# A change to a kernel

A Trainium2 kernel in raw Bass. Each change is traced through the code before it is run; then its result is given, and at the end why.

## The inputs

From the reference program:

~~~python
kernel_name = 'mk_xattn_ffn_d1_seqx_r4_185b08'
~~~

The reference program's inputs, by name, type and shape:

~~~text
x: float32 [8, 512, 256]
ctx_1024: float32 [8, 512, 256]
fside_1xSxS2_0: float32 [1, 512, 512]
mask_BxS2_bk0: bool [8, 512]
L0_xattn_in_proj_w: float32 [768, 256]
L0_xattn_in_proj_b: float32 [768]
L0_xattn_out_proj_w: float32 [256, 256]
L0_xattn_out_proj_b: float32 [256]
L0_ffn_w_gate: float32 [704, 256]
L0_ffn_w_up: float32 [704, 256]
L0_ffn_w_down: float32 [256, 704]
~~~

## The kernel

This version passes the check below. Parts that the changes do not touch are left out, as marked.

~~~python
from contextlib import ExitStack
import concourse.bass as bass
from concourse import mybir
P = 128
F32 = mybir.dt.float32
F32R = mybir.dt.float32r
U32 = mybir.dt.uint32
U8 = mybir.dt.uint8
ALU = mybir.AluOpType
ACT = mybir.ActivationFunctionType
AX = mybir.AxisListType
H, D = 16, 16
BLOCK = 16
MASKED = -(2.0 ** 100)
BIG = 3.0e38
LN_EPS = 1e-5
MIN_SCALE = 1e-12
MAGIC = 1.5 * 2.0 ** 22
TIE_DOWN = 1.0 + 2.0 ** -22
def xattn_ffn(nc, x, ctx, bias, mask, w_in, b_in, w_out, b_out, w_gate, w_up, w_down, out):
    B, S, E = x.shape
    I = w_gate.shape[0]
    NT = S // P
    EC = E // P
    SC = S // P
    TILES = 32
    UNIT = 8
    ROWS = B * NT
    IC = -(-I // P)
    ILAST = I - (IC - 1) * P
    NXB, NHB = E // BLOCK, I // BLOCK
    SCALE = float(D) ** -0.5
# ... lines 33 to 36 left out
    bias_v = bias.rearrange("o (t p) s -> p (o t) s", p=P)
    cx = ExitStack()
    with cx:
        def sb(name, shape, dt=F32):
            return cx.enter_context(nc.sbuf_tensor(name, shape, dt))
        def sem(name):
            return cx.enter_context(nc.semaphore(name))
# ... lines 44 to 51 left out
        def cut(*shape):
            n = 1
            for s in shape:
                n *= s
            a = att[:, used[0]:used[0] + n]
            used[0] += n
            assert used[0] <= att.shape[1], used[0]
            names = "abcd"[:len(shape)]
            if len(shape) == 1:
                return a
            return a.rearrange(f"p ({' '.join(names)}) -> p {' '.join(names)}",
                               **{k: s for k, s in zip(names[1:], shape[1:])})
        prob = cut(4, S)
        probT = cut(2, 4, SC, 2 * P)
        bias_raw = cut(NT, S)
        bias_m = cut(NT, S)
        mask_neg = cut(S)
        xn = cut(NT, E)
# ... lines 70 to 82 left out
        bv_bc = cut(E)
        bo_bc = cut(E)
        w_nat = probT.rearrange("p a b c d -> p (a b c d)")[:, 0:8 * E].rearrange("p (c e) -> p c e", c=8)
        neg_max = sb("neg_max", [P, 4])
        parity = sb("parity", [P, 2])
        b_qk = sb("b_qk", [P, 4])
        parity4 = sb("parity4", [P, 2])
# ... lines 90 to 98 left out
        qh = sb("qh", [P, 2, S], F32R)
        ql = sb("ql", [P, 2, S], F32R)
        kh = sb("kh", [P, S], F32R)
        kl = sb("kl", [P, S], F32R)
        q_stack = [sb(f"q_stack{o}", [P, 4, 2, S], F32R) for o in range(EC)]
        k_stack = [sb(f"k_stack{o}", [P, 4, S], F32R) for o in range(EC)]
        used[0] = 0
        GU = 2 * I
        w_guT = cut(EC, GU)
        w_dnT = cut(IC, E)
        QW = 2 * IC * E + 2 * I
# ... lines 110 to 133 left out
        w_dn_nat = wq[:, 2 * IC * E:QW].rearrange("p (c n) -> p c n", c=2)
        psum = cx.enter_context(nc.psum_tensor("psum", [P, 8, 512], F32))
        ps_score, ps_T, ps_O, ps_misc = psum[:, 0:4, :], psum[:, 4:6, :], psum[:, 6, :], psum[:, 7, :]
        T_LAG = 5
        TAKE_LAG = 4
        ps_gu = psum[:, 0:3, :].rearrange("p b n -> p (b n)")
        ps_x, ps_h, ps_y = psum[:, 3, :], psum[:, 4:6, :].rearrange("p b n -> p (b n)"), psum[:, 6:8, :]
        x0_in, xrest_in, w_in_sem, ctx_in, mask_in, bias_in, small_in = (
            sem(n) for n in ("x0_in", "xrest_in", "w_in", "ctx_in", "mask_in", "bias_in", "small_in"))
        waited = sem("waited")
        const_step, ident_ready = sem("const_step"), sem("ident_ready")
        parity_ready, bq_ready, vpad_zero = sem("parity_ready"), sem("bq_ready"), sem("vpad_zero")
        wT_ready, wT_taken = sem("wT_ready"), sem("wT_taken")
        score_ready = sem("score_ready")
        biased = sem("biased")
        exp_ready = sem("exp_ready")
        T_ready = sem("T_ready")
# ... lines 151 to 153 left out
        tp_ready, tp_taken = sem("tp_ready"), sem("tp_taken")
        q_ready, q_taken = sem("q_ready"), sem("q_taken")
        k_ready, k_taken = sem("k_ready"), sem("k_taken")
        v_ready, v_taken = sem("v_ready"), sem("v_taken")
        r_ready, r_taken = sem("r_ready"), sem("r_taken")
        o_ready, o_taken = sem("o_ready"), sem("o_taken")
        q_high, q_low = sem("q_high"), sem("q_low")
        k_high, k_low = sem("k_high"), sem("k_low")
        stacked = [sem(f"stacked{o}") for o in range(EC)]
        bias_ready = sem("bias_ready")
# ... lines 164 to 186 left out
        def wait(eng, s, value):
            if isinstance(value, int) and value <= 0:
                return
            eng.wait_ge(s, value)
        def batches(eng, body):
            body(0)
            with eng.Fori(1, B - 1) as b:
                body(b)
            body(B - 1)
        def plain(eng):
            eng.sem_inc(waited, 1)
        def is_first(b):
            return isinstance(b, int) and b == 0
        def is_last(b):
            return isinstance(b, int) and b == B - 1
        def tile_of(j):
            u, jj = j // UNIT, j % UNIT
            return u, u // 2, u % 2, (u // 2) * 2 + jj // 4, jj % 4
        def row_tiles(n):
            return range(-2, 6), (6, ROWS - 2), range(ROWS - 2, ROWS + 4)
        def ffn_loop(eng, step):
            first, (lo, hi), last = row_tiles(0)
            for n in first:
                step(n, n % 2)
            with eng.Fori(lo // 2, hi // 2) as pair:
                step(pair * 2, 0)
                step(pair * 2 + 1, 1)
            for n in last:
                step(n, n % 2)
        def live(m):
            return not isinstance(m, int) or 0 <= m < ROWS
        def one(m):
            return bass.ds(m, 1)
        @block.sync
        def _(sp):
# ... lines 222 to 225 left out
            with nc.allow_non_contiguous_dma(reason="biases, 4 bytes a row"):
                sp.dma_start(b_qk[:, :], b_in[0:2 * E].rearrange("(c p) -> p c", p=P)).then_inc(small_in, 16)
            sp.dma_start(bv_bc, b_in[2 * E:3 * E].rearrange("(o e) -> o e", o=1).to_broadcast([P, E])).then_inc(small_in, 16)
            sp.dma_start(bo_bc, b_out.rearrange("(o e) -> o e", o=1).to_broadcast([P, E])).then_inc(small_in, 16)
            sp.dma_start(mask_u8[:, :], mask[0:1, :].to_broadcast([P, S])).then_inc(mask_in, 16)
            sp.dma_start(bias_raw[:, :, :], bias_v).then_inc(bias_in, 16)
            sp.dma_start(x1[:, NT:ROWS, :], x_v[:, NT:ROWS, :]).then_inc(xrest_in, 16)
            def stack(n_oct, o, n_tiles_free):
                wait(sp, k_low, n_oct)
                plain(sp)
                wait(sp, score_ready, n_tiles_free)
                plain(sp)
                for j in range(4):
                    rows = slice(32 * j, 32 * j + 32)
                    for k in range(4):
                        src = slice(32 * k, 32 * k + 32)
                        sp.dma_start(k_stack[o][rows, k, :].bitcast(F32), (kh, kh, kl, kl)[j][src, :].bitcast(F32)).then_inc(stacked[o], 16)
                        sp.dma_start(q_stack[o][rows, k, :, :].bitcast(F32), (qh, ql, qh, ql)[j][src, :, :].bitcast(F32)).then_inc(stacked[o], 16)
            stack(1, 0, 0)
            def body(b):
                if not is_last(b):
                    nb = b + 1
                    wait(sp, tp_ready, 4 * b + 4)
                    plain(sp)
                    sp.dma_start(ctx_n[:, :, :], ctx_v[:, one(nb)].rearrange("p o t e -> p (o t) e")).then_inc(ctx_in, 16)
                    wait(sp, maskneg_ready, b + 1)
                    plain(sp)
                    sp.dma_start(mask_u8[:, :], mask[one(nb), :].to_broadcast([P, S])).then_inc(mask_in, 16)
                stack(2 * b + 2, 1, b * 2 * TILES)
                if not is_last(b):
                    stack(2 * b + 3, 0, b * 2 * TILES + TILES)
            batches(sp, body)
            sp.wait_ge(oT_ready, 2 * B)
            sp.wait_ge(o_ready, 2 * B)
            for g, w in enumerate((w_gate, w_up)):
                if g == 0:
# ... lines 262 to 265 left out
            def step(n, par):
                m = n - 4
                if live(m):
                    wait(sp, fout_ready, m + 1)
                    plain(sp)
                    sp.dma_start(out_v[:, one(m), :].rearrange("p o e -> p (o e)"), f_out[:, par, :]).then_inc(stored[par], 16)
# ... lines 272 to 275 left out
        def _(pool):
# ... lines 277 to 283 left out
            def rstd_of(n_batch):
                pool.wait_ge(meanvar_ready, 4 * n_batch)
                pool.tensor_tensor(var_eps[:, :], mean_var[:, :, 1], eps_t[:, :], ALU.add).then_inc(vareps_step, 1)
                pool.wait_ge(vareps_step, n_batch)
                pool.tensor_tensor(rstd[:, :], var_eps[:, :], neg_half[:, :], ALU.pow).then_inc(rstd_ready, 1)
            def rstd2_of(b):
                pool.wait_ge(meanvar2_ready, 4 * (b + 1))
                pool.tensor_tensor(var_eps2[:, :], mean_var_b[:, :, 1], eps_t[:, :], ALU.add).then_inc(vareps2_step, 1)
                pool.wait_ge(vareps2_step, b + 1)
                pool.tensor_tensor(rstd2[:, bass.ds(b * NT, NT)], var_eps2[:, :], neg_half[:, :], ALU.pow).then_inc(rstd2_ready, 1)
                pool.wait_ge(rstd2_ready, b + 1)
            def add_bo(b):
                pool.wait_ge(xn_ready, 4 * (b + 1))
                rows = x1[:, bass.ds(b * NT, NT), :]
                pool.tensor_tensor(rows, rows, bo_bc.unsqueeze(1).to_broadcast([P, NT, E]), ALU.add).then_inc(xbo_ready, 1)
            def lows(n_oct):
                pool.wait_ge(q_high, n_oct)
                pool.tensor_tensor(ql[:, :, :], q32, qh[:, :, :].bitcast(F32), ALU.subtract).then_inc(q_low, 1)
                pool.wait_ge(k_high, n_oct)
                pool.tensor_tensor(kl[:, :], k32, kh[:, :].bitcast(F32), ALU.subtract).then_inc(k_low, 1)
            def bias_of(b, b_prev):
                pool.wait_ge(maskneg_ready, b + 1)
                for tt in range(NT):
                    if b_prev is not None:
                        pool.wait_ge(biased, b_prev * 2 * TILES + TILES + (tt // 2 * 2 + 1) * UNIT + (tt % 2) * 4 + 4)
                    pool.tensor_tensor(bias_m[:, tt, :], bias_raw[:, tt, :], mask_neg, ALU.add).then_inc(bias_ready, 1)
            rstd_of(1)
            pool.wait_ge(bias_in, 16)
            bias_of(0, None)
            lows(1)
            pool.wait_ge(small_in, 48)
            add_bo(0)
            def body(b):
                lows(2 * b + 2)
                if not is_last(b):
                    rstd_of(b + 2)
                    add_bo(b + 1)
                if not is_first(b):
                    rstd2_of(b - 1)
                if not is_last(b):
                    lows(2 * b + 3)
                    bias_of(b + 1, b)
            batches(pool, body)
            pool.wait_ge(oT_ready, 2 * B)
            pool.wait_ge(o_ready, 2 * B)
            for g in range(2):
                last = pool.memset(w_gu_nat[:, g, IC - 1, :], 0.0)
            last.then_inc(g_pad, 1)
            rstd2_of(B - 1)
            def fp4_round(y, t, ready, n_ready, done, n_step):
                pool.wait_ge(ready, n_ready)
                plain(pool)
                pool.tensor_scalar(t, t, 1.0, MAGIC, ALU.max, ALU.mult).then_inc(p_step, 1)
                pool.wait_ge(p_step, n_step + 1)
                pool.tensor_tensor(y, y, t, ALU.add).then_inc(p_step, 1)
                pool.wait_ge(p_step, n_step + 2)
                return pool.tensor_tensor(y, y, t, ALU.subtract).then_inc(done, 1)
# ... lines 341 to 346 left out
                def steps(m_x, m_h):
                    mx = min(max(m_x, 0), ROWS) if isinstance(m_x, int) else m_x
                    mh = min(max(m_h, 0), ROWS) if isinstance(m_h, int) else m_h
                    return mx * 3 + mh * 2 + base
# ... lines 351 to 363 left out
        def _(act):
            def maskneg(b):
                act.wait_ge(mask_in, 16 * (b + 1))
                wait(act, bias_ready, 4 * b)
                act.activation(mask_neg, mask_u8[:, :], ACT.Copy, scale=MASKED).then_inc(maskneg_ready, 1)
            def take_T(bp, i):
                act.wait_ge(tp_ready, 4 * bp + i + 1)
                dst = (xnT, ctxT)[i // 2][:, i % 2, :]
                act.activation(dst, psum[:, 4 + i, :] if is_first(bp) else ps_misc, ACT.Copy).then_inc(tp_taken, 1)
            def take_q(n, o):
                act.wait_ge(q_ready, n + 1)
                wait(act, q_low, n)
                for r in range(2):
                    last = act.activation(q32[:, r, :], ps_misc, ACT.Identity, bias=b_q4[:, o, r:r + 1],
                                          scale=parity4[:, r:r + 1])
                last.then_inc(q_taken, 1)
            def take_k(n, o):
                act.wait_ge(k_ready, n + 1)
                wait(act, k_low, n)
                act.activation(k32, ps_misc, ACT.Identity, bias=b_qk[:, EC + o:EC + o + 1]).then_inc(k_taken, 1)
# ... lines 384 to 391 left out
            def period(b, o):
                first, last = is_first(b), is_last(b)
                n = 2 * b + o
                t0 = n * TILES
                for j in range(TILES):
                    u, half, r, tt, k = tile_of(j)
                    jj = j % UNIT
                    slot = j % 4
                    act.wait_ge(biased, t0 + j + 1)
                    act.activation(prob[:, slot, :], prob[:, slot, :], ACT.Exp, bias=neg_max[:, slot:slot + 1], scale=-1.0,
                                   accum_out=row_sum[:, o, tt * 8 + 2 * k + r:tt * 8 + 2 * k + r + 1]).then_inc(exp_ready, 1)
                    take_prob(b, o, j - TAKE_LAG, t0 + j - TAKE_LAG)
                    if (u, jj) == (0, 1) and (o == 0 or not last):
                        take_q(n + 1, 1 - o)
                    if (u, jj) == (0, 4) and (o == 0 or not last):
                        take_k(n + 1, 1 - o)
                    if (u, jj) == (1, 1) and not (first and o == 0):
                        take_r(n - 1)
                    if o == 0 and not last:
                        if (u, jj) in ((2, 0), (2, 5), (2, 7), (3, 2)):
                            take_T(b + 1, ((2, 0), (2, 5), (2, 7), (3, 2)).index((u, jj)))
                    if o == 1 and not last and (u, jj) == (1, 3):
                        maskneg(b + 1)
            def take_prob(b, o, j, i):
                if j % 2 == 0 or (isinstance(i, int) and i < 0):
                    return
                jm = j % TILES
                u, half, r, tt, k = tile_of(jm)
                act.wait_ge(T_ready, i + 1)
                units = (i - jm % UNIT) // UNIT if isinstance(i, int) else (2 * b + o) * 4 + (j - jm) // UNIT + u
                wait(act, pv_ready, units - 1)
                act.activation(probT[:, u % 2, k, :, (tt % 2) * P:(tt % 2) * P + P],
                               ps_T[:, 1, :].rearrange("p (c t) -> p c t", c=SC), ACT.Copy).then_inc(T_odd, 1)
            def take_r(n):
                act.wait_ge(r_ready, n + 1)
                wait(act, oT_ready, n)
                act.activation(inv_T, ps_misc, ACT.Copy).then_inc(r_taken, 1)
            def body(b):
                period(b, 0)
                period(b, 1)
# ... lines 432 to 461 left out
        def _(dve):
            def layernorm_stats(bp):
                wait(dve, rstd_ready, bp)
                plain(dve)
                for tt in range(NT):
                    dve.bn_stats(stats[:, tt, :], x1[:, one(bp * NT + tt), :].rearrange("p o e -> p (o e)")).then_inc(stats_step, 1)
                for tt in range(NT):
                    dve.wait_ge(stats_step, bp * NT + tt + 1)
                    plain(dve)
                    dve.bn_aggr(mean_var[:, tt, :], stats[:, tt, :]).then_inc(meanvar_ready, 1)
            def layernorm_apply(bp):
                dve.wait_ge(rstd_ready, bp + 1)
                dve.wait_ge(meanvar_ready, 4 * bp + 4)
                wait(dve, tp_ready, 4 * bp)
                for tt in range(NT):
                    dve.tensor_scalar(xn[:, tt, :], x1[:, one(bp * NT + tt), :].rearrange("p o e -> p (o e)"), mean_var[:, tt, 0:1],
                                      rstd[:, tt:tt + 1], ALU.subtract, ALU.mult).then_inc(xn_ready, 1)
            def highs(n, o_prev, n_stacked):
                dve.wait_ge(q_taken, n + 1)
                wait(dve, stacked[o_prev], n_stacked)
                dve.tensor_copy(qh[:, :, :], q32).then_inc(q_high, 1)
                dve.wait_ge(k_taken, n + 1)
                dve.tensor_copy(kh[:, :], k32).then_inc(k_high, 1)
            def take_v(n, o):
                dve.wait_ge(v_ready, n + 1)
                wait(dve, pv_ready, 4 * (n - 1))
                src = ps_misc.rearrange("p (c k r d) -> p r c k d", c=SC, r=2, d=D)
                bv = bv_bc[:, o * P:(o + 1) * P].rearrange("p (k r d) -> p r k d", r=2, d=D)
                dst = vpad[:, o].rearrange("p c (k r) m -> p r c k m", r=2)
                for r in range(2):
                    last = dve.tensor_tensor(dst[:, r, :, :, r * D:(r + 1) * D], src[:, r],
                                             bv[:, r].unsqueeze(1).to_broadcast([P, SC, 4, D]), ALU.add)
                last.then_inc(v_taken, 1)
            def inverse_sums(n, o):
                dve.wait_ge(exp_ready, (n + 1) * TILES)
                dve.reciprocal(inv_sum, row_sum[:, o, :]).then_inc(inv_step, 1)
                dve.wait_ge(inv_step, n + 1)
                wait(dve, r_ready, n)
                dve.tensor_copy(inv_exp.rearrange("p t h d -> p (t h) d"),
                                inv_sum.unsqueeze(2).to_broadcast([P, NT * 8, D])).then_inc(inv_ready, 1)
            def normalise(n, o):
                dve.wait_ge(r_taken, n + 1)
                dve.wait_ge(pv_ready, 4 * (n + 1))
                dve.tensor_tensor(oT[:, o, :], ps_O, inv_T, ALU.mult).then_inc(oT_ready, 1)
            def take_out(b, i, src):
                dve.wait_ge(o_ready, 2 * b + i + 1)
                dve.wait_ge(xbo_ready, b + 1)
                rows = x1[:, bass.ds(b * NT + 2 * i, 2), :].rearrange("p t e -> p (t e)")
                dve.tensor_tensor(rows, src, rows, ALU.add).then_inc(o_taken, 1)
                dve.wait_ge(o_taken, 2 * b + i + 1)
                plain(dve)
                for s in range(2):
                    dve.bn_stats(stats2[:, s, :], x1[:, one(b * NT + 2 * i + s), :].rearrange("p o e -> p (o e)")).then_inc(stats2_step, 1)
                for s in range(2):
                    dve.wait_ge(stats2_step, 4 * b + 2 * i + s + 1)
                    plain(dve)
                    dve.bn_aggr(mean_var_b[:, 2 * i + s, :], stats2[:, s, :]).then_inc(meanvar2_ready, 1)
                if i == 1:
                    dve.wait_ge(meanvar2_ready, 4 * (b + 1))
                    dve.tensor_copy(mean_var2[:, bass.ds(b * NT, NT), :], mean_var_b[:, :, :]).then_inc(mv2_copied, 1)
            def take_prob(b, o, j, i):
                if j % 2 == 1 or (isinstance(i, int) and i < 0):
                    return
                jm = j % TILES
                u, half, r, tt, k = tile_of(jm)
                dve.wait_ge(T_ready, i + 1)
                units = (i - jm % UNIT) // UNIT if isinstance(i, int) else (2 * b + o) * 4 + (j - jm) // UNIT + u
                wait(dve, pv_ready, units - 1)
                dve.tensor_copy(probT[:, u % 2, k, :, (tt % 2) * P:(tt % 2) * P + P],
                                ps_T[:, 0, :].rearrange("p (c t) -> p c t", c=SC)).then_inc(T_even, 1)
# ... lines 532 to 541 left out
            last.then_inc(bq_ready, 1)
            dve.wait_ge(x0_in, 16)
            layernorm_stats(0)
            dve.wait_ge(wT_ready, 1)
            dve.tensor_copy(w_inT.rearrange("p c e -> p (c e)"), psum[:, 0:3, :].rearrange("p b n -> p (b n)")).then_inc(wT_taken, 1)
            layernorm_apply(0)
            highs(0, 0, 0)
            dve.wait_ge(vpad_zero, 1)
            take_v(0, 0)
            dve.wait_ge(xrest_in, 16)
            def period(b, o):
                first, last = is_first(b), is_last(b)
                n = 2 * b + o
                t0 = n * TILES
                for j in range(TILES):
                    u, half, r, tt, k = tile_of(j)
                    jj = j % UNIT
                    slot = j % 4
                    dve.wait_ge(score_ready, t0 + j + 1)
                    dve.wait_ge(bias_ready, 4 * b + tt + 1)
                    wait(dve, T_ready, t0 + j - 3)
                    plain(dve)
                    dve.tensor_tensor_reduce(out=prob[:, slot, :], in0=ps_score[:, j % 4, :], in1=bias_m[:, tt, :], scale=-1.0,
                                             scalar=BIG, op0=ALU.add, op1=ALU.min,
                                             accum_out=neg_max[:, slot:slot + 1]).then_inc(biased, 1)
                    take_prob(b, o, j - TAKE_LAG, t0 + j - TAKE_LAG)
                    if (u, jj) == (0, 6) and (o == 0 or not last):
                        highs(n + 1, o, 512 * (b + 1))
                    if (u, jj) == (0, 4) and not (first and o == 0):
                        inverse_sums(n - 1, 1 - o)
                    if (u, jj) == (1, 3) and not (first and o == 0):
                        normalise(n - 1, 1 - o)
                    if (u, jj) == (1, 5) and (o == 0 or not last):
                        take_v(n + 1, 1 - o)
                    if o == 0 and not last:
                        if (u, jj) == (0, 2):
                            layernorm_stats(b + 1)
                        if (u, jj) == (1, 6):
                            layernorm_apply(b + 1)
                    if o == 1 and (u, jj) == (0, 0):
                        wait(dve, rstd2_ready, b)
                    if o == 0 and not first and (u, jj) in ((2, 3), (3, 5)):
                        take_out(b - 1, u - 2, ps_misc)
            def body(b):
                period(b, 0)
                period(b, 1)
# ... lines 588 to 595 left out
            def link(ins):
                ins.then_inc(f_step, 1)
                count[0] = count[0] + 1
                dve.wait_ge(f_step, count[0])
            def blocks(a):
                return a.rearrange("p (n k) -> p n k", k=BLOCK)
            def fp4_scale(v, y, t, am, sr, s):
                nb = am.shape[-1]
                link(dve.tensor_reduce(am, blocks(v), op=ALU.max, axis=AX.X, apply_absolute_value=True))
                dve.tensor_scalar(s, am, 1.0 / 6.0, MIN_SCALE, ALU.mult, ALU.max)
                link(dve.tensor_scalar(sr, am, TIE_DOWN / 6.0, MIN_SCALE, ALU.mult, ALU.max))
                link(dve.reciprocal(sr, sr))
                link(dve.tensor_tensor(blocks(y), blocks(v), sr.unsqueeze(2).to_broadcast([P, nb, BLOCK]), ALU.mult))
                return dve.tensor_scalar(t.bitcast(U32), y.bitcast(U32), 0x7F800000, None, ALU.bitwise_and)
# ... lines 610 to 612 left out
            X_STEPS, H_STEPS = 5, 4
            def step(n, par):
                def clip(m):
                    return min(max(m, 0), ROWS) if isinstance(m, int) else m
# ... lines 617 to 654 left out
        def _(pe):
            def transposes(out_, in_):
                return pe.transpose(out_, in_, ident[:, :])
            def make_T(bp, i, bank):
                if i < 2:
                    pe.wait_ge(xn_ready, 4 * bp + 4)
                else:
                    pe.wait_ge(ctx_in, 16 * (bp + 1))
                src = (xn, ctx_n)[i // 2]
                for tt in range(NT):
                    last = transposes(bank[:, tt * P:(tt + 1) * P], src[:, tt, (i % 2) * P:(i % 2 + 1) * P])
                last.then_inc(tp_ready, 1)
            def make_q(o):
                for c in range(EC):
                    last = pe.matmul(ps_misc, w_inT[:, c, o * P:(o + 1) * P], xnT[:, c, :], start=c == 0, stop=c == EC - 1)
                last.then_inc(q_ready, 1)
            def make_k(o):
                for c in range(EC):
                    last = pe.matmul(ps_misc, w_inT[:, c, E + o * P:E + (o + 1) * P], ctxT[:, c, :], start=c == 0, stop=c == EC - 1)
                last.then_inc(k_ready, 1)
            def make_v(o):
                for s in range(SC):
                    for c in range(EC):
                        last = pe.matmul(ps_misc[:, s * P:(s + 1) * P], ctxT[:, c, s * P:(s + 1) * P],
                                         w_inT[:, c, 2 * E + o * P:2 * E + (o + 1) * P], start=c == 0, stop=c == EC - 1)
                last.then_inc(v_ready, 1)
            def make_r(n):
                pe.wait_ge(inv_ready, n + 1)
                for tt in range(NT):
                    last = transposes(ps_misc[:, tt * P:(tt + 1) * P], inv_exp[:, tt].rearrange("p h d -> p (h d)"))
                last.then_inc(r_ready, 1)
            def make_out(b, i, bank):
                pe.wait_ge(oT_ready, 2 * b + 2)
                for s in range(2):
                    tt = 2 * i + s
                    for c in range(EC):
                        last = pe.matmul(bank[:, s * E:(s + 1) * E], oT[:, c, tt * P:(tt + 1) * P], w_outT[:, c, :],
                                         start=c == 0, stop=c == EC - 1)
                last.then_inc(o_ready, 1)
            def transpose_prob(j, i):
                if isinstance(i, int) and i < 0:
                    return
                pe.wait_ge(exp_ready, i + 1)
                if j % 2 == 0:
                    before = i // 2 if isinstance(i, int) else None
                    wait(pe, T_even, before if before is not None else half_of(i, j))
                else:
                    before = (i - 1) // 2 if isinstance(i, int) else None
                    wait(pe, T_odd, before if before is not None else half_of(i, j))
                for c in range(SC):
                    last = transposes(ps_T[:, j % 2, c * P:(c + 1) * P], prob[:, j % 4, c * P:(c + 1) * P])
                last.then_inc(T_ready, 1)
            place = {}
            def half_of(i, j):
                return place["period"] * (TILES // 2) + j // 2
            def values(o, u, c, units):
                half, r = u // 2, u % 2
                if c == 0:
                    pe.wait_ge(T_even, 4 * (units + 1))
                    pe.wait_ge(T_odd, 4 * (units + 1))
                for k in range(4):
                    last = pe.matmul(ps_O[32 * k:32 * k + 32, half * 2 * P:(half + 1) * 2 * P], vpad[:, o, c, 2 * k + r, :],
                                     probT[:, u % 2, k, c, :], start=(r == 0 and c == 0), stop=(r == 1 and c == SC - 1))
                if c == SC - 1:
                    last.then_inc(pv_ready, 1)
# ... lines 720 to 739 left out
            def period(b, o):
# ... lines 741 to 745 left out
                for j in range(TILES):
                    u, half, r, tt, k = tile_of(j)
                    jj = j % UNIT
                    wait(pe, biased, t0 + j - 3)
                    pe.matmul(ps_score[:, j % 4, :], q_stack[o][:, k, r, tt * P:(tt + 1) * P], k_stack[o][:, k, :],
                              start=True, stop=True).then_inc(score_ready, 1)
                    transpose_prob(j - T_LAG, t0 + j - T_LAG)
                    back, c = {6: (1, 0), 7: (1, 0), 0: (2, 1), 2: (2, 2), 4: (2, 3)}.get(jj, (0, 0))
                    if back and (jj not in (6, 7) or (jj == 7) == (u == 1)) and not (first and o == 0 and u < back):
                        pu, po = (u - back) % 4, o if u >= back else 1 - o
                        units = 4 * n + u - back
                        if c == 0 and pu == 0:
                            wait(pe, v_taken, n + 1)
                            wait(pe, oT_ready, n)
                        values(po, pu, c, units)
                    if (u, jj) == (0, 1) and (o == 0 or not last):
                        if o == 0:
                            pe.wait_ge(v_taken, n + 1)
                        elif not first:
                            pe.wait_ge(o_taken, 2 * b)
                        pe.wait_ge(tp_taken, 4 * b + 4 if o == 0 else 4 * b + 8)
                        make_q(1 - o)
                    if (u, jj) == (0, 5) and (o == 0 or not last):
                        pe.wait_ge(q_taken, n + 2)
                        make_k(1 - o)
                    if (u, jj) == (1, 1) and not (first and o == 0):
                        if o == 0 or not last:
                            pe.wait_ge(k_taken, n + 2)
                        else:
                            pe.wait_ge(o_taken, 2 * b)
                        make_r(n - 1)
                    if (u, jj) == (1, 5) and (o == 0 or not last):
                        pe.wait_ge(k_taken, n + 2)
                        wait(pe, r_taken, n)
                        make_v(1 - o)
                    if o == 0:
                        if not last and (u, jj) == (2, 1):
                            pe.wait_ge(v_taken, n + 2)
                            make_T(b + 1, 0, ps_misc)
                        if not first and (u, jj) == (2, 3):
                            pe.wait_ge(v_taken, n + 2)
                            if not last:
                                pe.wait_ge(tp_taken, 4 * b + 5)
                            make_out(b - 1, 0, ps_misc)
                        if not last and (u, jj) == (2, 6):
                            pe.wait_ge(tp_taken, 4 * b + 5)
                            wait(pe, o_taken, 2 * b - 1)
                            make_T(b + 1, 1, ps_misc)
                        if not last and (u, jj) == (3, 0):
                            pe.wait_ge(tp_taken, 4 * b + 6)
                            make_T(b + 1, 2, ps_misc)
                        if not last and (u, jj) == (3, 3):
                            pe.wait_ge(tp_taken, 4 * b + 7)
                            make_T(b + 1, 3, ps_misc)
                        if not first and (u, jj) == (3, 5):
                            if last:
                                pe.wait_ge(o_taken, 2 * b - 1)
                            else:
                                pe.wait_ge(tp_taken, 4 * b + 8)
                            make_out(b - 1, 1, ps_misc)
            def body(b):
                period(b, 0)
                period(b, 1)
            batches(pe, body)
            for c in range(1, SC):
                values(1, 2, c, 8 * B - 2)
                transpose_prob(TILES + c - 1 - T_LAG, 2 * B * TILES + c - 1 - T_LAG)
            for j in (3, 4):
                transpose_prob(TILES + j - T_LAG, 2 * B * TILES + j - T_LAG)
            pe.wait_ge(r_taken, 2 * B - 1)
            make_r(2 * B - 1)
            for c in range(SC):
# ... lines 818 to 878 left out
def split_at_banks(col, rows):
    to_bank = 512 - col % 512
    return [(0, rows)] if rows <= to_bank else [(0, to_bank), (to_bank, rows)]
_INS = ['x', 'ctx_1024', 'fside_1xSxS2_0', 'mask_BxS2_bk0', 'L0_xattn_in_proj_w', 'L0_xattn_in_proj_b',
        'L0_xattn_out_proj_w', 'L0_xattn_out_proj_b', 'L0_ffn_w_gate', 'L0_ffn_w_up', 'L0_ffn_w_down']
def kernel(**inputs):
# ... lines 885 to 890 left out
    for name in _INS:
        a = _np.ascontiguousarray(inputs[name])
        arrays[f"in_{name}_dram"] = a
        args.append(nc.dram_tensor(f"in_{name}_dram", a.shape, _mybir.dt.from_np(a.dtype), kind="ExternalInput").ap())
    shape = inputs['x'].shape
    args.append(nc.dram_tensor("out_0_dram", shape, _mybir.dt.float32, kind="ExternalOutput").ap())
# ... lines 897 to 900 left out
~~~

## The check

Each version is built for the chip and then run in the instruction-level simulator with its race detector on. The run must end, and the outputs must be finite and agree with the reference within bounds. A version can fail by a data race, a semaphore race, a deadlock, NaN or inf, wrong values, a read of memory that it has not written, or a refusal by the build. The simulator fills memory that was never written with NaN and refuses most reads of bytes that still belong to an earlier tile.

## Change 1, to the kernel above

~~~diff
--- before.py
+++ after.py
@@ -61,9 +61,9 @@
                 return a
             return a.rearrange(f"p ({' '.join(names)}) -> p {' '.join(names)}",
                                **{k: s for k, s in zip(names[1:], shape[1:])})
-        prob = cut(4, S)
+        RING = 8
+        prob = cut(RING, S)
         probT = cut(2, 4, SC, 2 * P)
-        bias_raw = cut(NT, S)
         bias_m = cut(NT, S)
         mask_neg = cut(S)
         xn = cut(NT, E)
@@ -83,7 +83,7 @@
         bv_bc = cut(E)
         bo_bc = cut(E)
         w_nat = probT.rearrange("p a b c d -> p (a b c d)")[:, 0:8 * E].rearrange("p (c e) -> p c e", c=8)
-        neg_max = sb("neg_max", [P, 4])
+        neg_max = sb("neg_max", [P, RING])
         parity = sb("parity", [P, 2])
         b_qk = sb("b_qk", [P, 4])
         parity4 = sb("parity4", [P, 2])
@@ -134,7 +134,7 @@
         w_dn_nat = wq[:, 2 * IC * E:QW].rearrange("p (c n) -> p c n", c=2)
         psum = cx.enter_context(nc.psum_tensor("psum", [P, 8, 512], F32))
         ps_score, ps_T, ps_O, ps_misc = psum[:, 0:4, :], psum[:, 4:6, :], psum[:, 6, :], psum[:, 7, :]
-        T_LAG = 5
+        T_LAG = 6
         TAKE_LAG = 4
         ps_gu = psum[:, 0:3, :].rearrange("p b n -> p (b n)")
         ps_x, ps_h, ps_y = psum[:, 3, :], psum[:, 4:6, :].rearrange("p b n -> p (b n)"), psum[:, 6:8, :]
@@ -228,10 +228,10 @@
             sp.dma_start(bv_bc, b_in[2 * E:3 * E].rearrange("(o e) -> o e", o=1).to_broadcast([P, E])).then_inc(small_in, 16)
             sp.dma_start(bo_bc, b_out.rearrange("(o e) -> o e", o=1).to_broadcast([P, E])).then_inc(small_in, 16)
             sp.dma_start(mask_u8[:, :], mask[0:1, :].to_broadcast([P, S])).then_inc(mask_in, 16)
-            sp.dma_start(bias_raw[:, :, :], bias_v).then_inc(bias_in, 16)
+            sp.dma_start(bias_m[:, :, :], bias_v).then_inc(bias_in, 16)
             sp.dma_start(x1[:, NT:ROWS, :], x_v[:, NT:ROWS, :]).then_inc(xrest_in, 16)
             def stack(n_oct, o, n_tiles_free):
-                wait(sp, k_low, n_oct)
+                wait(sp, q_low, n_oct)
                 plain(sp)
                 wait(sp, score_ready, n_tiles_free)
                 plain(sp)
@@ -239,8 +239,14 @@
                     rows = slice(32 * j, 32 * j + 32)
                     for k in range(4):
                         src = slice(32 * k, 32 * k + 32)
+                        sp.dma_start(q_stack[o][rows, k, :, :].bitcast(F32), (qh, ql, qh, ql)[j][src, :, :].bitcast(F32)).then_inc(stacked[o], 16)
+                wait(sp, k_low, n_oct)
+                plain(sp)
+                for j in range(4):
+                    rows = slice(32 * j, 32 * j + 32)
+                    for k in range(4):
+                        src = slice(32 * k, 32 * k + 32)
                         sp.dma_start(k_stack[o][rows, k, :].bitcast(F32), (kh, kh, kl, kl)[j][src, :].bitcast(F32)).then_inc(stacked[o], 16)
-                        sp.dma_start(q_stack[o][rows, k, :, :].bitcast(F32), (qh, ql, qh, ql)[j][src, :, :].bitcast(F32)).then_inc(stacked[o], 16)
             stack(1, 0, 0)
             def body(b):
                 if not is_last(b):
@@ -254,6 +260,10 @@
                 stack(2 * b + 2, 1, b * 2 * TILES)
                 if not is_last(b):
                     stack(2 * b + 3, 0, b * 2 * TILES + TILES)
+                    for tt in range(NT):
+                        sp.wait_ge(biased, b * 2 * TILES + TILES + (tt // 2 * 2 + 1) * UNIT + (tt % 2) * 4 + 4)
+                        plain(sp)
+                        sp.dma_start(bias_m[:, tt, :], bias_v[:, tt, :]).then_inc(bias_in, 16)
             batches(sp, body)
             sp.wait_ge(oT_ready, 2 * B)
             sp.wait_ge(o_ready, 2 * B)
@@ -301,15 +311,13 @@
                 pool.tensor_tensor(ql[:, :, :], q32, qh[:, :, :].bitcast(F32), ALU.subtract).then_inc(q_low, 1)
                 pool.wait_ge(k_high, n_oct)
                 pool.tensor_tensor(kl[:, :], k32, kh[:, :].bitcast(F32), ALU.subtract).then_inc(k_low, 1)
-            def bias_of(b, b_prev):
+            def bias_of(b):
                 pool.wait_ge(maskneg_ready, b + 1)
                 for tt in range(NT):
-                    if b_prev is not None:
-                        pool.wait_ge(biased, b_prev * 2 * TILES + TILES + (tt // 2 * 2 + 1) * UNIT + (tt % 2) * 4 + 4)
-                    pool.tensor_tensor(bias_m[:, tt, :], bias_raw[:, tt, :], mask_neg, ALU.add).then_inc(bias_ready, 1)
+                    pool.wait_ge(bias_in, 16 if is_first(b) else 64 * b + 16 * (tt - 3) + 16)
+                    pool.tensor_tensor(bias_m[:, tt, :], bias_m[:, tt, :], mask_neg, ALU.add).then_inc(bias_ready, 1)
             rstd_of(1)
-            pool.wait_ge(bias_in, 16)
-            bias_of(0, None)
+            bias_of(0)
             lows(1)
             pool.wait_ge(small_in, 48)
             add_bo(0)
@@ -322,7 +330,7 @@
                     rstd2_of(b - 1)
                 if not is_last(b):
                     lows(2 * b + 3)
-                    bias_of(b + 1, b)
+                    bias_of(b + 1)
             batches(pool, body)
             pool.wait_ge(oT_ready, 2 * B)
             pool.wait_ge(o_ready, 2 * B)
@@ -396,21 +404,21 @@
                 for j in range(TILES):
                     u, half, r, tt, k = tile_of(j)
                     jj = j % UNIT
-                    slot = j % 4
+                    slot = j % RING
                     act.wait_ge(biased, t0 + j + 1)
                     act.activation(prob[:, slot, :], prob[:, slot, :], ACT.Exp, bias=neg_max[:, slot:slot + 1], scale=-1.0,
                                    accum_out=row_sum[:, o, tt * 8 + 2 * k + r:tt * 8 + 2 * k + r + 1]).then_inc(exp_ready, 1)
                     take_prob(b, o, j - TAKE_LAG, t0 + j - TAKE_LAG)
-                    if (u, jj) == (0, 1) and (o == 0 or not last):
+                    if (u, jj) == (0, 3) and (o == 0 or not last):
                         take_q(n + 1, 1 - o)
-                    if (u, jj) == (0, 4) and (o == 0 or not last):
+                    if (u, jj) == (0, 7) and (o == 0 or not last):
                         take_k(n + 1, 1 - o)
                     if (u, jj) == (1, 1) and not (first and o == 0):
                         take_r(n - 1)
                     if o == 0 and not last:
-                        if (u, jj) in ((2, 0), (2, 5), (2, 7), (3, 2)):
-                            take_T(b + 1, ((2, 0), (2, 5), (2, 7), (3, 2)).index((u, jj)))
-                    if o == 1 and not last and (u, jj) == (1, 3):
+                        if (u, jj) in ((2, 1), (2, 7), (3, 1), (3, 3)):
+                            take_T(b + 1, ((2, 1), (2, 7), (3, 1), (3, 3)).index((u, jj)))
+                    if o == 1 and not last and (u, jj) == (1, 5):
                         maskneg(b + 1)
             def take_prob(b, o, j, i):
                 if j % 2 == 0 or (isinstance(i, int) and i < 0):
@@ -476,10 +484,11 @@
                 for tt in range(NT):
                     dve.tensor_scalar(xn[:, tt, :], x1[:, one(bp * NT + tt), :].rearrange("p o e -> p (o e)"), mean_var[:, tt, 0:1],
                                       rstd[:, tt:tt + 1], ALU.subtract, ALU.mult).then_inc(xn_ready, 1)
-            def highs(n, o_prev, n_stacked):
+            def high_q(n, o_prev, n_stacked):
                 dve.wait_ge(q_taken, n + 1)
                 wait(dve, stacked[o_prev], n_stacked)
                 dve.tensor_copy(qh[:, :, :], q32).then_inc(q_high, 1)
+            def high_k(n):
                 dve.wait_ge(k_taken, n + 1)
                 dve.tensor_copy(kh[:, :], k32).then_inc(k_high, 1)
             def take_v(n, o):
@@ -545,7 +554,8 @@
             dve.wait_ge(wT_ready, 1)
             dve.tensor_copy(w_inT.rearrange("p c e -> p (c e)"), psum[:, 0:3, :].rearrange("p b n -> p (b n)")).then_inc(wT_taken, 1)
             layernorm_apply(0)
-            highs(0, 0, 0)
+            high_q(0, 0, 0)
+            high_k(0)
             dve.wait_ge(vpad_zero, 1)
             take_v(0, 0)
             dve.wait_ge(xrest_in, 16)
@@ -556,31 +566,33 @@
                 for j in range(TILES):
                     u, half, r, tt, k = tile_of(j)
                     jj = j % UNIT
-                    slot = j % 4
+                    slot = j % RING
                     dve.wait_ge(score_ready, t0 + j + 1)
                     dve.wait_ge(bias_ready, 4 * b + tt + 1)
-                    wait(dve, T_ready, t0 + j - 3)
+                    wait(dve, T_ready, t0 + j - RING + 1)
                     plain(dve)
                     dve.tensor_tensor_reduce(out=prob[:, slot, :], in0=ps_score[:, j % 4, :], in1=bias_m[:, tt, :], scale=-1.0,
                                              scalar=BIG, op0=ALU.add, op1=ALU.min,
                                              accum_out=neg_max[:, slot:slot + 1]).then_inc(biased, 1)
                     take_prob(b, o, j - TAKE_LAG, t0 + j - TAKE_LAG)
-                    if (u, jj) == (0, 6) and (o == 0 or not last):
-                        highs(n + 1, o, 512 * (b + 1))
+                    if (u, jj) == (0, 5) and (o == 0 or not last):
+                        high_q(n + 1, o, 512 * (b + 1))
+                    if (u, jj) == (1, 0) and (o == 0 or not last):
+                        high_k(n + 1)
                     if (u, jj) == (0, 4) and not (first and o == 0):
                         inverse_sums(n - 1, 1 - o)
-                    if (u, jj) == (1, 3) and not (first and o == 0):
+                    if (u, jj) == (1, 4) and not (first and o == 0):
                         normalise(n - 1, 1 - o)
-                    if (u, jj) == (1, 5) and (o == 0 or not last):
+                    if (u, jj) == (1, 6) and (o == 0 or not last):
                         take_v(n + 1, 1 - o)
                     if o == 0 and not last:
                         if (u, jj) == (0, 2):
                             layernorm_stats(b + 1)
-                        if (u, jj) == (1, 6):
+                        if (u, jj) == (1, 1):
                             layernorm_apply(b + 1)
                     if o == 1 and (u, jj) == (0, 0):
                         wait(dve, rstd2_ready, b)
-                    if o == 0 and not first and (u, jj) in ((2, 3), (3, 5)):
+                    if o == 0 and not first and (u, jj) in ((2, 5), (3, 7)):
                         take_out(b - 1, u - 2, ps_misc)
             def body(b):
                 period(b, 0)
@@ -664,33 +676,37 @@
                 for tt in range(NT):
                     last = transposes(bank[:, tt * P:(tt + 1) * P], src[:, tt, (i % 2) * P:(i % 2 + 1) * P])
                 last.then_inc(tp_ready, 1)
-            def make_q(o):
-                for c in range(EC):
+            def make_q(o, chunks=(0, 1)):
+                for c in chunks:
                     last = pe.matmul(ps_misc, w_inT[:, c, o * P:(o + 1) * P], xnT[:, c, :], start=c == 0, stop=c == EC - 1)
-                last.then_inc(q_ready, 1)
-            def make_k(o):
-                for c in range(EC):
+                if 1 in chunks:
+                    last.then_inc(q_ready, 1)
+            def make_k(o, chunks=(0, 1)):
+                for c in chunks:
                     last = pe.matmul(ps_misc, w_inT[:, c, E + o * P:E + (o + 1) * P], ctxT[:, c, :], start=c == 0, stop=c == EC - 1)
-                last.then_inc(k_ready, 1)
-            def make_v(o):
-                for s in range(SC):
+                if 1 in chunks:
+                    last.then_inc(k_ready, 1)
+            def make_v(o, tiles=(0, 1, 2, 3)):
+                for s in tiles:
                     for c in range(EC):
                         last = pe.matmul(ps_misc[:, s * P:(s + 1) * P], ctxT[:, c, s * P:(s + 1) * P],
                                          w_inT[:, c, 2 * E + o * P:2 * E + (o + 1) * P], start=c == 0, stop=c == EC - 1)
-                last.then_inc(v_ready, 1)
+                if SC - 1 in tiles:
+                    last.then_inc(v_ready, 1)
             def make_r(n):
                 pe.wait_ge(inv_ready, n + 1)
                 for tt in range(NT):
                     last = transposes(ps_misc[:, tt * P:(tt + 1) * P], inv_exp[:, tt].rearrange("p h d -> p (h d)"))
                 last.then_inc(r_ready, 1)
-            def make_out(b, i, bank):
+            def make_out(b, i, bank, parts=(0, 1)):
                 pe.wait_ge(oT_ready, 2 * b + 2)
-                for s in range(2):
+                for s in parts:
                     tt = 2 * i + s
                     for c in range(EC):
                         last = pe.matmul(bank[:, s * E:(s + 1) * E], oT[:, c, tt * P:(tt + 1) * P], w_outT[:, c, :],
                                          start=c == 0, stop=c == EC - 1)
-                last.then_inc(o_ready, 1)
+                if 1 in parts:
+                    last.then_inc(o_ready, 1)
             def transpose_prob(j, i):
                 if isinstance(i, int) and i < 0:
                     return
@@ -702,7 +718,7 @@
                     before = (i - 1) // 2 if isinstance(i, int) else None
                     wait(pe, T_odd, before if before is not None else half_of(i, j))
                 for c in range(SC):
-                    last = transposes(ps_T[:, j % 2, c * P:(c + 1) * P], prob[:, j % 4, c * P:(c + 1) * P])
+                    last = transposes(ps_T[:, j % 2, c * P:(c + 1) * P], prob[:, j % RING, c * P:(c + 1) * P])
                 last.then_inc(T_ready, 1)
             place = {}
             def half_of(i, j):
@@ -750,59 +766,76 @@
                     pe.matmul(ps_score[:, j % 4, :], q_stack[o][:, k, r, tt * P:(tt + 1) * P], k_stack[o][:, k, :],
                               start=True, stop=True).then_inc(score_ready, 1)
                     transpose_prob(j - T_LAG, t0 + j - T_LAG)
-                    back, c = {6: (1, 0), 7: (1, 0), 0: (2, 1), 2: (2, 2), 4: (2, 3)}.get(jj, (0, 0))
-                    if back and (jj not in (6, 7) or (jj == 7) == (u == 1)) and not (first and o == 0 and u < back):
+                    back, c = {7: (1, 0), 1: (2, 1), 3: (2, 2), 5: (2, 3)}.get(jj, (0, 0))
+                    if (u, jj) == (1, 7):
+                        back = 0
+                    if (u, jj) == (2, 0):
+                        back, c = 2, 0
+                    if back and not (first and o == 0 and u < back):
                         pu, po = (u - back) % 4, o if u >= back else 1 - o
                         units = 4 * n + u - back
                         if c == 0 and pu == 0:
                             wait(pe, v_taken, n + 1)
                             wait(pe, oT_ready, n)
                         values(po, pu, c, units)
-                    if (u, jj) == (0, 1) and (o == 0 or not last):
-                        if o == 0:
-                            pe.wait_ge(v_taken, n + 1)
-                        elif not first:
-                            pe.wait_ge(o_taken, 2 * b)
-                        pe.wait_ge(tp_taken, 4 * b + 4 if o == 0 else 4 * b + 8)
-                        make_q(1 - o)
-                    if (u, jj) == (0, 5) and (o == 0 or not last):
-                        pe.wait_ge(q_taken, n + 2)
-                        make_k(1 - o)
-                    if (u, jj) == (1, 1) and not (first and o == 0):
+                    at = (u, jj)
+                    if o == 0 or not last:
+                        if at == (0, 2):
+                            if o == 0:
+                                pe.wait_ge(v_taken, n + 1)
+                            elif not first:
+                                pe.wait_ge(o_taken, 2 * b)
+                            pe.wait_ge(tp_taken, 4 * b + 4 if o == 0 else 4 * b + 8)
+                            make_q(1 - o, [0])
+                        if at == (0, 4):
+                            make_q(1 - o, [1])
+                        if at == (0, 6):
+                            pe.wait_ge(q_taken, n + 2)
+                            make_k(1 - o, [0])
+                        if at == (1, 0):
+                            make_k(1 - o, [1])
+                        if at == (1, 4):
+                            pe.wait_ge(k_taken, n + 2)
+                            wait(pe, r_taken, n)
+                            make_v(1 - o, [0, 1])
+                        if at == (1, 6):
+                            make_v(1 - o, [2, 3])
+                    if at == (1, 2) and not (first and o == 0):
                         if o == 0 or not last:
                             pe.wait_ge(k_taken, n + 2)
                         else:
                             pe.wait_ge(o_taken, 2 * b)
                         make_r(n - 1)
-                    if (u, jj) == (1, 5) and (o == 0 or not last):
-                        pe.wait_ge(k_taken, n + 2)
-                        wait(pe, r_taken, n)
-                        make_v(1 - o)
-                    if o == 0:
-                        if not last and (u, jj) == (2, 1):
+                    if o == 0 and not last:
+                        if at == (2, 2):
                             pe.wait_ge(v_taken, n + 2)
                             make_T(b + 1, 0, ps_misc)
-                        if not first and (u, jj) == (2, 3):
+                        if at == (3, 0):
+                            pe.wait_ge(tp_taken, 4 * b + 5)
+                            wait(pe, o_taken, 2 * b - 1)
+                            make_T(b + 1, 1, ps_misc)
+                        if at == (3, 2):
+                            pe.wait_ge(tp_taken, 4 * b + 6)
+                            make_T(b + 1, 2, ps_misc)
+                        if at == (3, 4):
+                            pe.wait_ge(tp_taken, 4 * b + 7)
+                            make_T(b + 1, 3, ps_misc)
+                    if o == 0 and not first:
+                        if at == (2, 4):
                             pe.wait_ge(v_taken, n + 2)
                             if not last:
                                 pe.wait_ge(tp_taken, 4 * b + 5)
-                            make_out(b - 1, 0, ps_misc)
-                        if not last and (u, jj) == (2, 6):
-                            pe.wait_ge(tp_taken, 4 * b + 5)
-                            wait(pe, o_taken, 2 * b - 1)
-                            make_T(b + 1, 1, ps_misc)
-                        if not last and (u, jj) == (3, 0):
-                            pe.wait_ge(tp_taken, 4 * b + 6)
-                            make_T(b + 1, 2, ps_misc)
-                        if not last and (u, jj) == (3, 3):
-                            pe.wait_ge(tp_taken, 4 * b + 7)
-                            make_T(b + 1, 3, ps_misc)
-                        if not first and (u, jj) == (3, 5):
+                            make_out(b - 1, 0, ps_misc, [0])
+                        if at == (2, 6):
+                            make_out(b - 1, 0, ps_misc, [1])
+                        if at == (3, 6):
                             if last:
                                 pe.wait_ge(o_taken, 2 * b - 1)
                             else:
                                 pe.wait_ge(tp_taken, 4 * b + 8)
-                            make_out(b - 1, 1, ps_misc)
+                            make_out(b - 1, 1, ps_misc, [0])
+                        if at == (3, 7):
+                            make_out(b - 1, 1, ps_misc, [1])
             def body(b):
                 period(b, 0)
                 period(b, 1)
@@ -810,7 +843,7 @@
             for c in range(1, SC):
                 values(1, 2, c, 8 * B - 2)
                 transpose_prob(TILES + c - 1 - T_LAG, 2 * B * TILES + c - 1 - T_LAG)
-            for j in (3, 4):
+            for j in range(SC - 1, T_LAG):
                 transpose_prob(TILES + j - T_LAG, 2 * B * TILES + j - T_LAG)
             pe.wait_ge(r_taken, 2 * B - 1)
             make_r(2 * B - 1)
~~~

### Trace

1. The diff, hunk by hunk.
 - `prob` and `neg_max` grow from 4 slots to `RING = 8`; `bias_raw` goes.
 - `T_LAG` goes from 5 to 6.
 - The bias DMA now targets `bias_m`. `stack` sends the q blocks after `q_low`, then the k blocks after `k_low`.
 - SP gains four `bias_m` reload DMAs per non-last batch, all on `bias_in`.
 - Pool `bias_of` adds in place and waits on `bias_in` for each tt.
 - ACT moves take_q, take_k, take_T and maskneg.
 - DVE splits `highs`, widens the `T_ready` wait and moves several points.
 - PE splits make_q, make_k, make_v and make_out, and moves the `values` points and the tail.

2. Space. With S = 512 and NT = 4, `prob` gains 4·512·4 = 8192 bytes and `bias_raw` returned NT·512·4 = 8192. `neg_max` grows by 16 bytes. No sum is needed.

3. Ring of 8. Does DVE overwrite a slot still being read? For tile j it waits `T_ready >= t0 + j - 7`, so the transpose of tile j-8, the slot's last reader, is complete. That transpose waited `exp_ready`, so the `neg_max` slot is free too. TILES is 32, a multiple of 8, and a negative j wraps properly: (-6)%8 = 2 = 26%8. Score banks stay at `j % 4`, guarded by `biased, t0 + j - 3`. Closed.

4. Lag 6 against TAKE_LAG 4. DVE or ACT at tile j waits for the transpose of j-4, which PE issues at step j+2. PE there needs `biased` only for tile j-2, `exp` of j-4 and the take of j-6, done at tile j-2. No cycle. The tail issues transposes 26, 27, 28, then `range(3, 6)` gives 29, 30, 31: all are covered.

5. q/k handoff. make_q runs at PE steps 2 and 4, take_q at ACT 3, high_q at DVE 5. PE step 6 waits `q_taken` before make_k chunk 0; chunk 1 is at step 8, take_k at ACT 7, high_k at DVE 8. ACT 7 first needs the transpose of tile 3 (PE step 9), and PE step 9 needs no `k_taken`; step 10 does. Is `kh` overwritten under a live DMA? high_q has already waited for the full `stacked[o_prev]` total of 512·(b+1), and DVE runs in program order. Pool's `lows` needs `k_high` at DVE 8, before layernorm_apply at DVE 9 asks for the rstd that follows it. Closed.

6. Rest of `ps_misc`. make_r is at step 10 after `k_taken`; take_r is at ACT 9, which first needs PE step 11. make_v is at 12 and 14 after `r_taken`; take_v is at DVE 14. make_T is at 18, 24, 26, 28; take_T at ACT 17, 23, 25, 27. ACT 17 needs PE step 19 and step 20 waits the take; ACT 23 needs 25 and step 26 waits; ACT 25 needs 27 and step 28 waits; ACT 27 needs 29 and step 30 waits. make_out is at 20, 22 and 30, 31; take_out is at DVE 21 and 31, and step 24 waits `o_taken`. Each use has its handoff.

7. Split accumulation. Does an interleaved start disturb a group? The chunks of make_q and make_k are separated by matmuls into score, ps_T and ps_O banks only. make_v and make_out complete both c values of each column block before the next start. Per the Trainium skill's PSUM page a start clears bits and not data, so finished blocks survive.

8. `values`. Unit 3 of the previous period begins at step 7 and finishes at 9, 11, 13; unit 0 is moved to step 16, then 17, 19, 21. normalise is at DVE 12 and needs `pv_ready` from step 13; step 16 waits `oT_ready`. DVE 12 also needs the transpose of tile 8 at step 14, which comes before step 16. In the first period the `u < back` guard skips steps 7, 9, 11, 13. No deadlock and no early overwrite of ps_O.

9. Bias reload, write side. For tt = 0 SP waits `biased` at +12 within period 1; the last use of tt = 0 is u = 1, jj = 3, j = 11. The other thresholds are 16, 28 and 32, matching j = 15, 27, 31. The overwritten tile has no remaining reader. SP's later ctx and mask waits do not feed that period. Closed.

10. Bias reload, count side. The initial load gives 16. In body(0) four DMAs add 16 each, to totals 32, 48, 64, 80. Pool in `bias_of(1)` waits `64*1 + 16*(tt-3) + 16`, which is 32, 48, 64, 80. A middle batch b = 2 gives 96, 112, 128, 144 after a base of 80. The last batch's final wait is the full total 64b + 16. The totals are right if the DMAs complete in issue order.

11. Do they? The issuing lines are
 `sp.wait_ge(biased, ...)`, `plain(sp)`, `sp.dma_start(bias_m[:, tt, :], ...).then_inc(bias_in, 16)`.
 Nothing waits for DMA tt = 0 before DMA tt = 1 is issued: the only gate is DVE progress from +12 to +16, and DVE does not consume the new tile 0 until the next batch. Pool's wait for 32 does not gate SP either. So both DMAs, and later all four, may be in flight on one semaphore.

12. The Trainium skill's DMA page states that completion is not FIFO per issuing engine, that up to 16 engines post their increments independently, and that two DMAs in flight on one semaphore can fill a wait before the earlier has landed. Pool's `wait_ge(bias_in, 32)` can therefore be met by tt = 1's increments while tt = 0 is incomplete. Pool's in-place add would then touch `bias_m[:, 0, :]` while its DMA still writes it.

13. Does another line close it? `maskneg_ready, b + 1` follows ACT step (1,5) of period 1, which orders Pool after DVE tiles, not after any bias DMA. Only tt = 3 waits for the full total. By contrast, `stacked` is waited at all 512 counts, `small_in` at 48, and `ctx_in` and `mask_in` have one DMA outstanding at a time. The intermediate waits on `bias_in` stay open.

14. Forecast. Ring, lag, PE schedule and PSUM handoffs close on printed lines. Parts of kernel, period and step are left out and do not order the bias DMAs as printed. The fault expected first is the semaphore race on `bias_in` in batch 0's reload, where Pool's waits for 32, 48 and 64 can be met by different DMAs' increments. The resulting data race on `bias_m` follows from it and ranks second. A checker that assumes in-order completion on SP's queue would let the version through.

Verdict before the run: it fails with a semaphore race (chance of passing: 13 in 100).

### Result

The version failed with a semaphore race.

~~~text
SemaphoreRace: Pool (I-470) waits for semaphore $105 bias_in >= 32, which can be met by SP (I-182) (incremented it to 32) and also by SP (I-185) (incremented it to 48): on hardware the wait may pass after either.
~~~

## Trying a fix

Steps 11 and 12 found it: SP's reloads I-182 and I-185 raise bias_in to 32 and 48, and Pool's I-470 waits for 32. The repair needs a count per row. A single full-total wait would also do, but would give up the row-by-row adds.

~~~diff
--- before.py
+++ after.py
@@ -141,4 +141,5 @@
         x0_in, xrest_in, w_in_sem, ctx_in, mask_in, bias_in, small_in = (
             sem(n) for n in ("x0_in", "xrest_in", "w_in", "ctx_in", "mask_in", "bias_in", "small_in"))
+        bias_row = [sem(f"bias_row{tt}") for tt in range(NT)]
         waited = sem("waited")
         const_step, ident_ready = sem("const_step"), sem("ident_ready")
@@ -264,5 +265,5 @@
                         sp.wait_ge(biased, b * 2 * TILES + TILES + (tt // 2 * 2 + 1) * UNIT + (tt % 2) * 4 + 4)
                         plain(sp)
-                        sp.dma_start(bias_m[:, tt, :], bias_v[:, tt, :]).then_inc(bias_in, 16)
+                        sp.dma_start(bias_m[:, tt, :], bias_v[:, tt, :]).then_inc(bias_row[tt], 16)
             batches(sp, body)
             sp.wait_ge(oT_ready, 2 * B)
@@ -315,5 +316,5 @@
                 pool.wait_ge(maskneg_ready, b + 1)
                 for tt in range(NT):
-                    pool.wait_ge(bias_in, 16 if is_first(b) else 64 * b + 16 * (tt - 3) + 16)
+                    pool.wait_ge(bias_in if is_first(b) else bias_row[tt], 16 if is_first(b) else 16 * b)
                     pool.tensor_tensor(bias_m[:, tt, :], bias_m[:, tt, :], mask_neg, ALU.add).then_inc(bias_ready, 1)
             rstd_of(1)
~~~

Each bias_row[tt] gains 16 per reload, so batch b waits for 16 * b. The next reload of that row waits for biased, which follows bias_ready and hence Pool's wait; no later increment can meet it. bias_in keeps only the initial 16. Four semaphores are added. The remaining risk is a second fault in the moved schedule that the first message hid. Chance of passing: 80 in 100.

The patched version passed the check.

The run confirms that one semaphore per row removes the semaphore race on `bias_in`, and that no second fault stops the check; the patched version was not run on a chip. It cures the fault: each `bias_row[tt]` has one reload outstanding, and Pool waits for it in full. The row-by-row adds stay; four semaphores are spent. The run shows that the build accepted the four. A count per row was not strictly needed: if SP waited for each reload's full count on `bias_in` before it issued the next, the row-by-row adds could stay on one semaphore (not run).

## Why change 1 failed

The rule comes from the Trainium skill's DMA page: DMAs from one issuer need not complete in order, and two in flight on one semaphore can fill a wait meant for the first. Here, with reloads of 16 each on one semaphore, an increment that Pool's wait did not count is safe only when it is ordered after the wait or after the increments that the wait counted; the later reloads were ordered after neither.

The kernel before the change had one bias DMA, waited at its full 16.

By the page's rule a chip could meet the fault (not run): Pool could add to bytes not yet landed, and the late DMA could overwrite the sum.

The trace in hindsight. The forecast was right; steps 11 and 12 decided it, and they hold. The result settles step 14's doubt: this checker does not assume in-order completion on SP's queue. The data race on `bias_m`, ranked second, was not reported by any run. The patched version leaves the ring, the lag and the PE points of steps 3 to 8 untouched and passes, though no run tested those parts alone. The tail is partly left out.

To carry over. When one load waited in full becomes several DMAs counted on one semaphore, check that each later DMA is issued after the consumer's wait or after the earlier DMAs have completed, or that every consumer waits for the total of those in flight, or give each DMA in flight its own semaphore. Otherwise a wait at an intermediate count identifies no particular DMA.
